# A change to a kernel

A Trainium2 kernel in raw Bass. Each change is traced through the code before it is run; then its result is given, and at the end why.

## The inputs

From the reference program:

~~~python
kernel_name = 'mk_adaln_attn_ffn_d2_seqx_r4_374d90'
~~~

The reference program's inputs, by name, type and shape:

~~~text
x: float32 [4, 512, 512]
fside_BxSxS_0: float32 [4, 512, 512]
cond_512: float32 [4, 128]
L0_cond_w: float32 [512]
L0_cond_u: float32 [512]
L0_attn_in_proj_w: float32 [2368, 512]
L0_attn_conv_w: float32 [1280, 4]
L0_attn_dt_bias: float32 [64]
L0_attn_A_log: float32 [64]
L0_attn_D: float32 [64]
L0_attn_norm_w: float32 [1024]
L0_attn_out_proj_w: float32 [512, 1024]
L0_cond2_w: float32 [512]
L0_cond2_u: float32 [512]
L0_ffn_w1: float32 [2048, 512]
L0_ffn_w2: float32 [512, 2048]
L1_cond_w: float32 [512]
L1_cond_u: float32 [512]
L1_attn_Wq: float32 [512, 2048]
L1_attn_Wk: float32 [512, 512]
L1_attn_Wv: float32 [512, 512]
L1_attn_Wo: float32 [2048, 512]
L1_cond2_w: float32 [512]
L1_cond2_u: float32 [512]
L1_ffn_W: float32 [512, 512]
L1_ffn_ln_w: float32 [512]
L1_ffn_ln_b: float32 [512]
~~~

## The kernel

This version passes the check below. Parts that the changes do not touch are left out, as marked.

~~~python
from contextlib import ExitStack
import numpy as np
import concourse.bass as bass
from concourse import mybir
F32 = mybir.dt.float32
BF16 = mybir.dt.bfloat16
ALU = mybir.AluOpType
ACT = mybir.ActivationFunctionType
AX = mybir.AxisListType
P = 128
B, S, C = 4, 512, 512
CT = C // P
TT = S // P
# ... lines 14 to 18 left out
INNER = 4 * C
QH, KVH, HD = 32, 8, 64
# ... lines 21 to 23 left out
EXP_LN = "natural_log_exp_and_others"
# ... lines 25 to 35 left out
class Cond:
    def __init__(self, nc, work, xs, setup, which, x_dram, mid=None):
        self.nc, self.setup, self.which, self.cin, self.xs, self.x_dram = nc, setup, which, setup.cin, xs, x_dram
        self.mid = self.cin if mid is None else mid
        self.slots = r = work.shape[1] // 6
        self.f, self.ek, self.e, self.ekv, self.nb, self.db = (work[:, r * i:r * i + r, :] for i in range(6))
        self.ve, self.df, self.nf = self.f, self.ek, self.ekv
        self.past = B * (which - setup.first)
        (self.x_landed, self.clamped, self.exps, self.products, self.scanned, self.sums, self.den_ready, self.inverse,
         self.sigmoid, self.ready, self.order, self.quotient, self.ln_done, *self.f_landed) = setup.cond_sems
    def sync_x(self, sp, b):
        sp.dma_start(self.xs[:, :, :], self.x_dram[b, :, :].rearrange("(j p) t -> p j t", p=P)).then_inc(self.x_landed, 16)
    def sync(self, sp, b):
        n = b + self.past
        for j in range(CT):
# ... lines 51 to 62 stand in the diff
            act.wait_ge(self.clamped, n * 8 + 2 * j + 2)
            nc.scalar.activation(self.ek[:, q, :], self.ek[:, q, :], ACT.Exp).then_inc(self.exps, 1)
            yield
            nc.scalar.activation(self.e[:, q, :], self.e[:, q, :], ACT.Exp).then_inc(self.exps, 1)
            yield
        def inverse(j):
            q = j % self.slots
            act.wait_ge(self.den_ready, n * 4 + j + 1)
            nc.scalar.activation(self.df[:, q, :], self.df[:, q, :], ACT.Ln).then_inc(self.ln_done, 1)
            yield
# ... lines 73 to 84 stand in the diff
            if j < CT:
# ... lines 86 to 97 stand in the diff
            yield
            pool.wait_ge(self.products, n * 12 + 3 * j + 2)
            nc.gpsimd.tensor_tensor(self.ve[:, q, :], self.e[:, q, :], self.f[:, q, :], ALU.mult).then_inc(self.products, 1)
            yield
        def sums(j):
            q = j % self.slots
            pool.wait_ge(self.scanned, n * 16 + 4 * j + 1)
            nc.gpsimd.tensor_tensor(self.db[:, q, :], self.db[:, q, :], self.e[:, q, :], ALU.add).then_inc(self.sums, 1)
            yield
            pool.wait_ge(self.scanned, n * 16 + 4 * j + 2)
# ... lines 108 to 119 stand in the diff
            if j < CT:
                yield from products(j)
            if j >= lag:
                yield from sums(j - lag)
    def gate_vector(self, v, b, tiles=range(CT)):
        n = b + self.past
        for j in tiles:
# ... lines 127 to 138 stand in the diff
            nc.vector.tensor_scalar(self.ek[:, q, :], self.f[:, q, :], 30.0, None, ALU.min).then_inc(self.clamped, 1)
            nc.vector.tensor_scalar(self.e[:, q, :], self.f[:, q, :], setup.u[:, w, j:j + 1], 30.0, ALU.add, ALU.min).then_inc(self.clamped, 1)
        def finish(j):
            q = j % self.slots
            v.wait_ge(self.inverse, n * 4 + j + 1)
            nc.vector.scalar_tensor_tensor(out=self.mid[:, j, :], in0=self.nf[:, q, :], scalar=setup.gain[:, one],
                                           in1=self.df[:, q, :], op0=ALU.mult, op1=ALU.mult).then_inc(self.quotient, 1)
            yield
# ... lines 147 to 149 left out
        def scan(j, out, x, back):
# ... lines 151 to 153 left out
            nc.vector.tensor_tensor_scan(out[:, q, way], decay, x[:, q, way], 0.0, ALU.mult, ALU.add).then_inc(self.scanned, 1)
        def sums(j):
            q = j % self.slots
            v.wait_ge(self.sums, n * 8 + 2 * j + 2)
            v.wait_ge(self.scanned, n * 16 + 4 * j + 4)
            nc.vector.tensor_tensor(self.df[:, q, :], self.df[:, q, :], self.db[:, q, :], ALU.add).then_inc(self.order, 1)
            yield
            nc.vector.tensor_tensor(self.nf[:, q, :], self.nf[:, q, :], self.nb[:, q, :], ALU.add).then_inc(self.order, 1)
            v.wait_ge(self.order, n * 8 + 2 * j + 2)
            nc.vector.tensor_scalar(self.df[:, q, :], self.df[:, q, :], 1e-8, None, ALU.max).then_inc(self.den_ready, 1)
            yield
        def scans(j):
            v.wait_ge(self.exps, n * 8 + 2 * j + 2)
            scan(j, self.db, self.ek, True)
            yield
            v.wait_ge(self.products, n * 12 + 3 * j + 1)
            scan(j, self.nb, self.ekv, True)
            yield
            v.wait_ge(self.products, n * 12 + 3 * j + 2)
            v.wait_ge(self.scanned, n * 16 + 4 * j + 1)
            scan(j, self.df, self.ek, False)
            yield
            v.wait_ge(self.scanned, n * 16 + 4 * j + 2)
            scan(j, self.nf, self.ekv, False)
            yield
# ... lines 179 to 189 stand in the diff
                yield
                yield from middle(j)
                yield from finish(j)
        else:
            for j in range(CT + 2):
                if j >= 2:
                    yield from finish(j - 2)
                if j < CT:
                    clamp(j)
                    yield
                if 1 <= j <= CT:
                    yield from middle(j - 1)
def whole(part):
    for _ in part:
        pass
def some(part, count):
    for _ in range(count):
        next(part, None)
class Ahead:
    def __init__(self, cond, b):
        self.cond, self.b = cond, b
# ... lines 211 to 215 left out
class Consts:
    pass
def setup_phase(nc, ctx, a):
    k = Consts()
# ... lines 220 to 226 stand in the diff
    k.u = ctx.enter_context(nc.sbuf_tensor("u", [P, 4, CT], F32))
    k.decay = ctx.enter_context(nc.sbuf_tensor("decay", [P, 4, CT, B], F32))
    k.cin = ctx.enter_context(nc.sbuf_tensor("cin", [P, CT, S], F32))
    k.f_dram = a["fT"]
    k.gain = ctx.enter_context(nc.sbuf_tensor("gain", [P, B], F32))
    with ExitStack() as c:
        w = c.enter_context(nc.sbuf_tensor("w", [P, 4 * CT], F32))
        cond = c.enter_context(nc.sbuf_tensor("condT", [P, B], F32))
# ... lines 235 to 237 left out
        landed, ones, summed, sig, dec, done, first = (c.enter_context(nc.semaphore(f"setup_{n}"))
                                                for n in ("landed", "ones", "summed", "sig", "dec", "done", "first"))
        with nc.Block() as block:
# ... lines 241 to 261 left out
            def _(v):
                nc.vector.memset(k.ones[:, :], 1.0).then_inc(ones, 1)
                v.wait_ge(sig, 1)
                nc.vector.tensor_scalar(k.gain[:, :], tf[:, :], 0.2, 0.8, ALU.mult, ALU.add).then_inc(first, 1)
                nc.vector.tensor_scalar(half[:, :], tf[:, :], 0.5, 0.5, ALU.mult, ALU.add).then_inc(first, 1)
                v.wait_ge(first, 2)
# ... lines 268 to 273 left out
def mamba_phase(nc, a, k, x_in, x_out):
    with ExitStack() as c:
        def sb(n, shape, dt=F32):
            return c.enter_context(nc.sbuf_tensor("m_" + n, shape, dt))
        def sem(n):
            return c.enter_context(nc.semaphore("m_" + n))
# ... lines 280 to 299 left out
        work = sb("work", [P, 20, S])
# ... lines 301 to 328 left out
        cond = Cond(nc, work[:, 14:20, :], work[:, 0:4, :], k, 0, x_in)
        after = k.last > 1 and Cond(nc, work[:, 14:20, :], work[:, 0:4, :], k, 1, x_out)
# ... lines 331 to 333 left out
        pe_in, pe_bt, pe_dt, pe_xt1, pe_cb, pe_cd, pe_st, pe_xt2, pe_yo, pe_ex, pe_seg, pe_yd, pe_ssq, pe_out = (
            sem("pe_" + n) for n in "in bt dt xt1 cb cd st xt2 yo ex seg yd ssq out".split())
        pe_z = sem("pe_z")
        act_evac, act_silu, act_dt, act_exp, act_ex, act_sq, act_rinv, act_zs, act_w, act_neg = (
            sem("act_" + n) for n in "evac silu dt exp ex sq rinv zs w neg".split())
# ... lines 339 to 349 left out
        def _(sp):
# ... lines 351 to 357 left out
            def batch(b, ahead):
# ... lines 359 to 397 left out
        def _(pe):
            pe.wait_ge(win_landed, 16)
            pe.wait_ge(pool_init, 3)
            def batch(b, ahead):
# ... lines 402 to 411 left out
                order = [10] + list(range(10))
# ... lines 413 to 522 left out
        def _(act):
            first = cond0.scalar(act, 0)
# ... lines 525 to 530 left out
            def batch(b, ahead):
                later = ahead.cond.scalar(act, ahead.b) if ahead else iter(())
# ... lines 533 to 607 left out
        def _(pool):
# ... lines 609 to 612 left out
            def batch(b, ahead):
                pool.wait_ge(dv_cdsb, b + 1)
                for n in range(1, NCH - 1):
                    pool.wait_ge(dv_st, b * 14 + 2 * n)
                    nc.gpsimd.tensor_tensor(prev[:, n, :].rearrange("p (h e) -> p h e", h=HEADS),
                                            prev[:, n - 1, :].rearrange("p (h e) -> p h e", h=HEADS),
                                            cd[:, n, :].unsqueeze(2).broadcast_to([P, HEADS, HP]), ALU.mult).then_inc(pool_st, 1)
                later = ahead.cond.gpsimd(pool, ahead.b) if ahead else iter(())
                def finish(m):
                    pool.wait_ge(dv_y, b * HT + m + 1)
                    pool.wait_ge(act_xd, b * HT + m + 1)
                    nc.gpsimd.tensor_tensor(yts[m % 2], yts[m % 2], xc[:, m, :], ALU.add).then_inc(pool_yt, 1)
                    pool.wait_ge(act_zs, b * HT + m + 1)
                    pool.wait_ge(pool_yt, b * HT + m + 1)
                    nc.gpsimd.tensor_tensor(y[:, m, :], y[:, m, :], yts[m % 2], ALU.mult).then_inc(pool_y, 1)
                for n in range(HT * TT):
                    if n % TT == 0 and n:
                        finish(n // TT - 1)
                    if n >= FIRST:
                        some(later, (0, 3, 0, 0, 2, 0, 0)[(n - FIRST) % TILE])
                whole(later)
                finish(HT - 1)
            passes(pool, batch, cond, after)
        @block.vector
        def _(v):
# ... lines 638 to 649 left out
            def batch(b, ahead):
                later = ahead.cond.vector(v, ahead.b) if ahead else iter(())
# ... lines 652 to 709 left out
                for n in range(NCH - 1):
                    for h in range(2):
# ... lines 712 to 715 left out
                        else:
                            v.wait_ge(pool_st, b * 6 + n)
                            nc.vector.tensor_tensor(dst, dst, bank[2 + 2 * (n % 2) + h][:, :], ALU.add).then_inc(dv_st, 1)
                yl = Link(v, dv_yorder, HT, b * HT)
                for m in range(HT):
# ... lines 721 to 743 left out
                    nc.vector.tensor_tensor(yts[m % 2].rearrange("p (t q l) -> p t q l", q=2, l=CHUNK),
                                            diag[:, :, 0:TT * CHUNK].rearrange("p q (t l) -> p t q l", l=CHUNK),
                                            t1[:, :].rearrange("p (t q l) -> p t q l", q=2, l=CHUNK), ALU.add).then_inc(dv_y, 1)
# ... lines 747 to 750 left out
                for o in range(CT):
# ... lines 752 to 755 left out
                    nc.vector.tensor_tensor(xres[:, o % 2, :], xres[:, o % 2, :], tmp, ALU.add).then_inc(dv_res, 1)
# ... lines 757 to 760 left out
def quantized_weight(nc, v, link, w, wq, scale, cols=2048):
    n = w.shape[1]
    for i in range(0, n, cols):
        part = w[:, i:i + cols]
        link(nc.vector.tensor_scalar(part, part, scale, ROUND, ALU.mult, ALU.add))
        link(nc.vector.tensor_scalar(part, part, ROUND + 1.0, ROUND - 1.0, ALU.min, ALU.max))
        link(nc.vector.tensor_scalar(wq[:, i:i + cols], part, ROUND, None, ALU.subtract))
def ffn0_phase(nc, a, k, x_in, x_out):
    with ExitStack() as c:
        def sb(n, shape, dt=F32):
            return c.enter_context(nc.sbuf_tensor("f_" + n, shape, dt))
# ... lines 772 to 782 stand in the diff
        h = sb("h", [P, 2, INNER])
        hqt = sb("hqt", [P, 2, INNER], BF16)
        hq = sb("hq", [P, 2, IT, P], BF16)
        sc = sb("sc", [P, 2, 2, 10])
        halfpow = sb("halfpow", [P, 1])
        sqj = sb("sqj", [P, INNER], BF16)
        sqx = sb("sqx", [P, C], BF16)
        yo = sb("yo", [P, 2, C])
# ... lines 791 to 796 left out
        cond = Cond(nc, work, xs, k, 1, x_in, mid=mid)
        after = k.last > 2 and Cond(nc, work, xs, k, 2, x_out, mid=mid)
        w_landed, res_in, stored = sem("w_landed"), sem("res_in"), sem("stored")
        pe_sum, pe_x, pe_xq, pe_m1, pe_hq, pe_m2, pe_o = (sem("pe_" + n) for n in "sum x xq m1 hq m2 o".split())
        act_gelu, act_xq, act_y, act_first = (sem("act_" + n) for n in "gelu xq y first".split())
        pool_half = sem("pool_half")
# ... lines 803 to 808 stand in the diff
        @block.sync
        def _(sp):
# ... lines 811 to 822 stand in the diff
                sp.wait_ge(dv_o, b * TT + TT)
                apart(sp, k)
                sp.dma_start(x_out[b, :, :].rearrange("(j p) t -> p j t", p=P), xres[:, :, :]).then_inc(stored, 16)
                sp.wait_ge(stored, b * 16 + 16)
                apart(sp, k)
            passes(sp, batch, cond, after)
        @block.tensor
        def _(pe):
            pe.wait_ge(dv_wsum, 2)
            nc.tensor.matmul(x_ps[:, 0:2], k.ones[:, :], wsc[:, 0:2], start=True, stop=True).then_inc(pe_sum, 1)
            pe.wait_ge(dv_w, NW)
            def batch(b, ahead):
                def tokens(t):
                    if t == 0:
                        pe.wait_ge(cond.ready, (b + cond.past) * CT + CT)
                    pe.wait_ge(dv_xt, b * TT + t)
                    for j in range(CT):
                        mm = nc.tensor.transpose(x_ps[:, j * P:(j + 1) * P], cin[:, j, t * P:(t + 1) * P], k.ident[:, :])
                    mm.then_inc(pe_x, 1)
                def up(t):
# ... lines 843 to 849 left out
                    for o in range(4):
                        n = 4 * t + o
                        if n >= 2:
                            pe.wait_ge(act_first, b * 16 + n - 1)
                        else:
                            pe.wait_ge(act_first, b * 16)
# ... lines 856 to 859 left out
                def down(t):
# ... lines 861 to 870 left out
                    for i in range(IT):
                        mm = nc.tensor.matmul(m2_ps[:, :], hq[:, q, i, :], w2q[:, i, :], start=(i == 0), stop=(i == IT - 1))
                    mm.then_inc(pe_m2, 1)
                def out(t):
                    pe.wait_ge(act_y, b * TT + t + 1)
                    pe.wait_ge(dv_o, b * TT + t)
                    for j in range(CT):
# ... lines 878 to 888 stand in the diff
                out(TT - 1)
            passes(pe, batch, cond, after)
        @block.scalar
# ... lines 892 to 904 stand in the diff
                    for o in range(4):
                        n = 4 * t + o
                        act.wait_ge(pe_m1, b * 16 + n + 1)
                        if o == 0 and t >= 2:
                            act.wait_ge(dv_hq, b * TT + t - 1)
                        nc.scalar.activation(h[:, q, o * 512:(o + 1) * 512], m1_ps[n % 2][:, :], ACT.Gelu, scale=sc[:, q, 0, 8:9]).then_inc(act_first, 1)
                    act.wait_ge(act_first, b * 16 + 4 * t + 4)
                    nc.scalar.activation(h[:, q, :], h[:, q, :], ACT.Gelu).then_inc(act_gelu, 1)
                    act.wait_ge(act_gelu, b * TT + t + 1)
                    nc.scalar.activation(sqj[:, :], h[:, q, :], ACT.Square, accum_out=sc[:, q, 1, 0:1]).then_inc(act_ss[1], 1)
                def last(t):
                    act.wait_ge(pe_m2, b * TT + t + 1)
                    act.wait_ge(dv_scale[1], b * TT + t + 1)
# ... lines 918 to 931 stand in the diff
        @block.gpsimd
        def _(pool):
# ... lines 934 to 963 stand in the diff
                wl(nc.vector.tensor_scalar(wsc[:, 2 + i:3 + i], x_ps[:, i:i + 1], 1.0 / (C * INNER), 1e-5, ALU.mult, ALU.max))
                wl(nc.vector.reciprocal(wsc[:, 4 + i:5 + i], wsc[:, 2 + i:3 + i]))
                wl(nc.vector.tensor_scalar(wsc[:, 6 + i:7 + i], wsc[:, 2 + i:3 + i], 1.0 / 127.0, None, ALU.mult))
# ... lines 967 to 973 stand in the diff
                    s = [sc[:, q, i, x:x + 1] for x in range(10)]
                    link(nc.vector.tensor_reduce(s[3], src, AX.X, ALU.max, apply_absolute_value=True))
                    v.wait_ge(act_ss[i], b * TT + t + 1)
                    nc.vector.tensor_scalar(s[1], s[0], 1e-24, None, ALU.max).then_inc(dv_ss[i], 1)
# ... lines 978 to 981 left out
                    link(nc.vector.reciprocal(s[6], s[5]))
                    link(nc.vector.tensor_scalar(s[7], s[6], 127.0, s[4], ALU.mult, ALU.mult))
                    nc.vector.tensor_scalar(s[8], s[5], wsc[:, 6 + i:7 + i], None, ALU.mult).then_inc(dv_scale[i], 1)
                    link(nc.vector.tensor_scalar(rounded, src, s[7], ROUND, ALU.mult, ALU.add))
# ... lines 986 to 991 stand in the diff
                    quantize(t, 0, xr[:, t % 2, :], C, xr[:, t % 2, :], xqt[:, t % 2, :], dv_xq)
                def second(t):
# ... lines 994 to 999 stand in the diff
                def last(t):
                    v.wait_ge(pe_o, b * TT + t + 1)
                    if t == 0:
                        v.wait_ge(res_in, b * 16 + 16)
# ... lines 1004 to 1026 stand in the diff
        def sb(n, shape, dt=F32):
            return c.enter_context(nc.sbuf_tensor("a_" + n, shape, dt))
        def sem(n):
            return c.enter_context(nc.semaphore("a_" + n))
        NP_ = 6
        LAG = 4
        NS = 2 * QT * TT
        wq, wk, wv, wo = sb("wq", [P, CT, QH * HD]), sb("wk", [P, CT, C]), sb("wv", [P, CT, C]), sb("wo", [P, QT, C])
# ... lines 1035 to 1040 left out
        work = sb("work", [P, 12 + NP_, S])
# ... lines 1042 to 1051 left out
        cond = Cond(nc, cwork, xs, k, 2, x_in)
        after = k.last > 3 and Cond(nc, cwork, xs, k, 3, x_out)
        w_landed, res_in, stored = sem("w_landed"), sem("res_in"), sem("stored")
# ... lines 1055 to 1057 left out
        pe_qkv, pe_s, pe_t, pe_o, pe_out = (sem("pe_" + n) for n in "qkv s t o out".split())
        act_qkv, act_exp, act_o = (sem("act_" + n) for n in "qkv exp o".split())
        pool_rot, pool_p, pool_zero = (sem("pool_" + n) for n in "rot p zero".split())
        dv_cos, dv_rot, dv_k, dv_max, dv_inv, dv_pt, dv_res = (sem("dv_" + n) for n in "cos rot k max inv pt res".split())
        block = c.enter_context(nc.Block())
        @block.sync
        def _(sp):
            sp.dma_start(cos[:, :], a["cos"]).then_inc(w_landed, 16)
            sp.dma_start(sin[:, :], a["sin"]).then_inc(w_landed, 16)
            sp.dma_start(causal[:, :], a["causal"]).then_inc(w_landed, 16)
# ... lines 1068 to 1070 left out
            def batch(b, ahead):
# ... lines 1072 to 1101 left out
        def _(pe):
            pe.wait_ge(w_landed, 3 * 16)
            pe.wait_ge(pool_zero, 1)
            def batch(b, ahead):
                for n in range(24):
                    if n % 4 == 0 and n <= 8:
                        pe.wait_ge(big_landed[n // 4], 16)
                    if n == 0:
                        pe.wait_ge(cond.ready, (b + cond.past) * CT + CT)
# ... lines 1111 to 1173 left out
        def _(act):
# ... lines 1175 to 1179 left out
            def batch(b, ahead):
                later = ahead.cond.scalar(act, ahead.b) if ahead else iter(())
# ... lines 1182 to 1195 left out
                for n in range(NS):
# ... lines 1197 to 1202 left out
                    nc.scalar.activation(probs[:, n % NP_, 0:w], bank[n % 3][:, 0:w], ACT.Exp, bias=nmax[:, n % 8:n % 8 + 1],
                                         accum_out=total[:, n % 8:n % 8 + 1]).then_inc(act_exp, 1)
# ... lines 1205 to 1214 left out
        def _(pool):
# ... lines 1216 to 1219 left out
            def batch(b, ahead):
                later = ahead.cond.gpsimd(pool, ahead.b) if ahead else iter(())
                for g in range(5):
                    for i in range(4):
                        pool.wait_ge(swap[g % 2], b * (192, 128)[g % 2] + 64 * (g // 2) + 64)
                        nc.gpsimd.tensor_tensor(swapped[g % 2][:, i, :], swapped[g % 2][:, i, :], sin[:, :], ALU.mult).then_inc(pool_rot, 1)
                for n in range(NS):
                    w = (n % TT + 1) * P
                    pool.wait_ge(dv_inv, b * NS + n + 1)
                    apart(pool, k)
                    nc.gpsimd.tensor_scalar(probs[:, n % NP_, 0:w], probs[:, n % NP_, 0:w], total[:, n % 8:n % 8 + 1], 1.0,
                                            ALU.mult, ALU.mult).then_inc(pool_p, 1)
                    if n >= FIRST and (n - FIRST) % TILE in (6, 8, 10, 17, 19):
                        next(later, None)
                whole(later)
            passes(pool, batch, cond, after)
        @block.vector
        def _(v):
# ... lines 1238 to 1242 left out
            def batch(b, ahead):
                later = ahead.cond.vector(v, ahead.b) if ahead else iter(())
                for g in range(5):
                    v.wait_ge(swap[g % 2], b * (192, 128)[g % 2] + 64 * (g // 2) + 64)
                    for i in range(4):
# ... lines 1248 to 1252 left out
                        if g == 0:
                            for h in range(2):
                                r = slice(64 * h, 64 * h + 64)
                                nc.vector.tensor_tensor(keys[r, 2 * i + h, :], kraw[r, i, :], swapped[0][r, i, :], ALU.add).then_inc(dv_k, 1)
                        else:
                            nc.vector.tensor_tensor(src, src, swapped[g % 2][:, i, :], ALU.add).then_inc(dv_rot, 1)
                def largest(n):
                    w = (n % TT + 1) * P
                    v.wait_ge(pe_s, b * NS + n + 1)
                    nc.vector.tensor_reduce(nmax[:, n % 8:n % 8 + 1], bank[n % 3][:, 0:w], AX.X, ALU.max, negate=True).then_inc(dv_max, 1)
                def inverse(n):
                    v.wait_ge(act_exp, b * NS + n + 1)
                    nc.vector.reciprocal(total[:, n % 8:n % 8 + 1], total[:, n % 8:n % 8 + 1]).then_inc(dv_inv, 1)
# ... lines 1266 to 1282 left out
                for o in range(CT):
# ... lines 1284 to 1286 left out
                    nc.vector.tensor_tensor(xres[:, o, :], xres[:, o, :], bank[o % 2][:, :], ALU.add).then_inc(dv_res, 1)
# ... lines 1288 to 1290 left out
def ffn1_phase(nc, a, k, x_in, x_out):
    with ExitStack() as c:
        def sb(n, shape, dt=F32):
            return c.enter_context(nc.sbuf_tensor("l_" + n, shape, dt))
        def sem(n):
            return c.enter_context(nc.semaphore("l_" + n))
        w = sb("w", [P, CT, C])
        ln = sb("ln", [P, 2, CT])
        wsc = sb("wsc", [P, 4])
# ... lines 1300 to 1302 left out
        work = sb("work", [P, 12, S])
# ... lines 1304 to 1308 left out
        cond, after = Cond(nc, work, xs, k, 3, x_in, mid=mid), None
        w_landed, res_in, stored = sem("w_landed"), sem("res_in"), sem("stored")
        pe_sum, pe_mean, pe_var, pe_out = (sem("pe_" + n) for n in "sum mean var out".split())
        act_sq, act_rstd, act_xn = (sem("act_" + n) for n in "sq rstd xn".split())
        dv_w, dv_wsum, dv_xc, dv_xn, dv_res, dv_const = (sem("dv_" + n) for n in "w wsum xc xn res const".split())
        block = c.enter_context(nc.Block())
        NW = 2 + 3
        @block.sync
        def _(sp):
# ... lines 1318 to 1320 left out
            sp.dma_start(w[:, :, :], a["wf"]).then_inc(w_landed, 16)
            sp.dma_start(ln[:, 0, :], a["lnw"]).then_inc(w_landed, 16)
            sp.dma_start(ln[:, 1, :], a["lnb"]).then_inc(w_landed, 16)
            def batch(b, ahead):
                if ahead:
                    sp.wait_ge(cond.ready, (b + cond.past) * CT + CT)
                    apart(sp, k)
                    ahead.cond.sync_x(sp, ahead.b)
                    ahead.cond.sync(sp, ahead.b)
                sp.dma_start(xres[:, :, :], x_in[b, :, :].rearrange("(j p) t -> p j t", p=P)).then_inc(res_in, 16)
                sp.wait_ge(dv_res, b * CT + CT)
                apart(sp, k)
                sp.dma_start(x_out[b, :, :].rearrange("(j p) t -> p j t", p=P), xres[:, :, :]).then_inc(stored, 16)
                sp.wait_ge(stored, b * 16 + 16)
                apart(sp, k)
            passes(sp, batch, cond, after)
        @block.tensor
        def _(pe):
            pe.wait_ge(dv_wsum, 1)
            nc.tensor.matmul(bank[0][:, 0:1], k.ones[:, :], wsc[:, 0:1], start=True, stop=True).then_inc(pe_sum, 1)
            pe.wait_ge(dv_w, NW)
            pe.wait_ge(dv_const, 2)
            def batch(b, ahead):
                pe.wait_ge(dv_xc, b * CT)
                for j in range(CT):
                    pe.wait_ge(cond.ready, (b + cond.past) * CT + j + 1)
                    mm = nc.tensor.matmul(bank[0][:, :], mean_of[:, :], cin[:, j, :], start=(j == 0), stop=(j == CT - 1))
                mm.then_inc(pe_mean, 1)
                for j in range(CT):
                    pe.wait_ge(act_sq, b * CT + j + 1)
                    mm = nc.tensor.matmul(bank[1][:, :], mean_of[:, :], sq[:, j, :], start=(j == 0), stop=(j == CT - 1))
                mm.then_inc(pe_var, 1)
                pe.wait_ge(act_xn, b * CT + CT)
                pe.wait_ge(dv_res, b * CT)
                for o in range(CT):
                    for j in range(CT):
                        mm = nc.tensor.matmul(bank[2 + o][:, :], w[:, j, o * P:(o + 1) * P], cin[:, j, :], start=(j == 0), stop=(j == CT - 1))
                    mm.then_inc(pe_out, 1)
            passes(pe, batch, cond, after)
        @block.scalar
        def _(act):
            if k.first == 3:
                cond.gate_scalar(act, 0)
                whole(cond.scalar(act, 0))
# ... lines 1365 to 1371 stand in the diff
                some(later, 4)
                act.wait_ge(pe_var, b + 1)
                nc.scalar.activation(rstd[:, :], bank[1][:, :], ACT.Ln, bias=eps[:, 0:1]).then_inc(act_rstd, 1)
                act.wait_ge(act_rstd, b * 2 + 1)
                nc.scalar.activation(rstd[:, :], rstd[:, :], ACT.Exp, scale=-0.5).then_inc(act_rstd, 1)
                for j in range(CT):
                    act.wait_ge(dv_xn, b * CT + j + 1)
                    nc.scalar.activation(cin[:, j, :], cin[:, j, :], ACT.Identity, scale=ln[:, 0, j:j + 1], bias=ln[:, 1, j:j + 1]).then_inc(act_xn, 1)
                whole(later)
                if ahead:
                    ahead.cond.gate_scalar(act, ahead.b)
            passes(act, batch, cond, after)
        @block.gpsimd
        def _(pool):
            if k.first == 3:
# ... lines 1387 to 1393 stand in the diff
            nc.vector.memset(mean_of[:, :], 1.0 / C).then_inc(dv_const, 1)
            nc.vector.memset(eps[:, :], 1e-5).then_inc(dv_const, 1)
            if k.first == 3:
                whole(cond.vector(v, 0))
                cond.gate_vector(v, 0)
            v.wait_ge(w_landed, 48)
            flat = w[:, :, :].rearrange("p k n -> p (k n)")
            nc.vector.tensor_reduce(wsc[:, 0:1], flat, AX.X, ALU.add, apply_absolute_value=True).then_inc(dv_wsum, 1)
            wl = Link(v, dv_w, NW, 0)
            v.wait_ge(pe_sum, 1)
            wl(nc.vector.tensor_scalar(wsc[:, 1:2], bank[0][:, 0:1], 1.0 / (C * C), None, ALU.mult))
            wl(nc.vector.reciprocal(wsc[:, 2:3], wsc[:, 1:2]))
# ... lines 1406 to 1412 stand in the diff
                    nc.vector.tensor_tensor(cin[:, j, :], cin[:, j, :], bank[0][:, :], ALU.subtract).then_inc(dv_xc, 1)
                some(later, 10)
                v.wait_ge(act_rstd, b * 2 + 2)
                for j in range(CT):
                    nc.vector.tensor_tensor(cin[:, j, :], cin[:, j, :], rstd[:, :], ALU.mult).then_inc(dv_xn, 1)
                some(later, 6)
                some(later, 10)
                v.wait_ge(res_in, b * 16 + 16)
                for o in range(CT):
                    v.wait_ge(pe_out, b * CT + o + 1)
                    nc.vector.tensor_tensor(xres[:, o, :], xres[:, o, :], bank[2 + o][:, :], ALU.add).then_inc(dv_res, 1)
                    if o == 1:
                        whole(later)
                if ahead:
                    ahead.cond.gate_vector(v, ahead.b)
# ... lines 1428 to 1431 left out
        k.first, k.last = first, last
# ... lines 1433 to 1469 left out
def laid_out(i):
    f = lambda n: np.asarray(i[n])
    t = lambda x: np.ascontiguousarray(x)
    pairs = f("L1_attn_Wq").reshape(C, KVH // 2, 2, QH // KVH, HD).transpose(0, 1, 3, 2, 4).reshape(C, QH * HD)
# ... lines 1474 to 1483 left out
        "w1T": tiles(f("L0_ffn_w1").T), "w2T": tiles(f("L0_ffn_w2").T),
        "wq": tiles(pairs), "wk": tiles(f("L1_attn_Wk")), "wv": tiles(f("L1_attn_Wv")), "wo": tiles(pairo),
        "wf": tiles(f("L1_ffn_W")), "lnw": columns(f("L1_ffn_ln_w")), "lnb": columns(f("L1_ffn_ln_b")),
# ... lines 1487 to 1498 left out
~~~

## The check

Each version is built for the chip and then run in the instruction-level simulator with its race detector on. The run must end, and the outputs must be finite and agree with the reference within bounds. A version can fail by a data race, a semaphore race, a deadlock, NaN or inf, wrong values, a read of memory that it has not written, or a refusal by the build. The simulator fills memory that was never written with NaN and refuses most reads of bytes that still belong to an earlier tile.

## Change 1, to the kernel above

~~~diff
--- before.py
+++ after.py
@@ -51,12 +51,12 @@
             if j >= self.slots:
                 sp.wait_ge(self.sums, n * 8 + 2 * (j - self.slots + 1))
                 apart(sp, self.setup)
-            sp.dma_start(self.f[:, j % self.slots, :], self.setup.f_dram[b, j * P:(j + 1) * P, :]).then_inc(self.f_landed[j % 2], 16)
+            sp.dma_start(self.f[:, j % self.slots, :], self.setup.f_dram[b, j * P:(j + 1) * P, :]).then_inc(self.f_landed[j], 16)
     def gate_scalar(self, act, b):
         act.wait_ge(self.x_landed, (b + self.past) * 16 + 16)
         self.nc.scalar.activation(self.xs[:, :, :], self.xs[:, :, :], ACT.Sigmoid).then_inc(self.sigmoid, 1)
         self.nc.scalar.preload_act_table_set(EXP_LN)
-    def scalar(self, act, b, pairs=False):
+    def scalar(self, act, b, group=0):
         nc, n = self.nc, b + self.past
         def exps(j):
             q = j % self.slots
@@ -73,12 +73,11 @@
             act.wait_ge(self.ln_done, n * 4 + j + 1)
             nc.scalar.activation(self.df[:, q, :], self.df[:, q, :], ACT.Exp, scale=-1.0).then_inc(self.inverse, 1)
             yield
-        if pairs:
-            for j in range(0, CT, 2):
-                yield from exps(j)
-                yield from exps(j + 1)
-                yield from inverse(j)
-                yield from inverse(j + 1)
+        if group:
+            for j in range(0, CT, group):
+                for step in (exps, inverse):
+                    for i in range(j, j + group):
+                        yield from step(i)
             return
         lag = self.slots - 1
         for j in range(CT + lag):
@@ -86,12 +85,12 @@
                 yield from exps(j)
             if j >= lag:
                 yield from inverse(j - lag)
-    def gpsimd(self, pool, b, pairs=False):
+    def gpsimd(self, pool, b, group=0):
         nc, n = self.nc, b + self.past
         def products(j):
             q = j % self.slots
             pool.wait_ge(self.exps, n * 8 + 2 * j + 2)
-            pool.wait_ge(self.f_landed[j % 2], n * 32 + 16 * (j // 2) + 16)
+            pool.wait_ge(self.f_landed[j], n * 16 + 16)
             nc.gpsimd.tensor_tensor(self.ekv[:, q, :], self.ek[:, q, :], self.f[:, q, :], ALU.mult).then_inc(self.products, 1)
             yield
             nc.gpsimd.tensor_tensor(self.e[:, q, :], self.e[:, q, :], self.ek[:, q, :], ALU.subtract).then_inc(self.products, 1)
@@ -108,12 +107,11 @@
             pool.wait_ge(self.products, n * 12 + 3 * j + 3)
             nc.gpsimd.tensor_tensor(self.nb[:, q, :], self.nb[:, q, :], self.ve[:, q, :], ALU.add).then_inc(self.sums, 1)
             yield
-        if pairs:
-            for j in range(0, CT, 2):
-                yield from products(j)
-                yield from products(j + 1)
-                yield from sums(j)
-                yield from sums(j + 1)
+        if group:
+            for j in range(0, CT, group):
+                for step in (products, sums):
+                    for i in range(j, j + group):
+                        yield from step(i)
             return
         lag = self.slots - 1
         for j in range(CT + lag):
@@ -127,12 +125,12 @@
             v.wait_ge(self.sigmoid, n + 1)
             v.wait_ge(self.quotient, n * 4 + j + 1)
             self.nc.vector.tensor_tensor(self.cin[:, j, :], self.mid[:, j, :], self.xs[:, j, :], ALU.mult).then_inc(self.ready, 1)
-    def vector(self, v, b, pairs=False):
+    def vector(self, v, b, group=0):
         nc, setup, w, n = self.nc, self.setup, self.which, b + self.past
         one = bass.ds(b, 1) if not isinstance(b, int) else slice(b, b + 1)
         def clamp(j):
             q = j % self.slots
-            v.wait_ge(self.f_landed[j % 2], n * 32 + 16 * (j // 2) + 16)
+            v.wait_ge(self.f_landed[j], n * 16 + 16)
             if j >= self.slots:
                 v.wait_ge(self.sums, n * 8 + 2 * (j - self.slots) + 2)
                 v.wait_ge(self.quotient, n * 4 + j - self.slots + 1)
@@ -179,11 +177,11 @@
         def middle(j):
             yield from scans(j)
             yield from sums(j)
-        if pairs:
-            for j in range(0, CT, 2):
+        if group:
+            for j in range(0, CT, group):
                 for step in (clamp_, scans, sums, finish):
-                    yield from step(j)
-                    yield from step(j + 1)
+                    for i in range(j, j + group):
+                        yield from step(i)
         elif self.slots == 1:
             for j in range(CT):
                 clamp(j)
@@ -220,7 +218,7 @@
     k.apart = {e.engine: ctx.enter_context(nc.semaphore(f"apart_{n}"))
                for n, e in (("sync", nc.sync), ("tensor", nc.tensor), ("gpsimd", nc.gpsimd))}
     k.cond_sems = [ctx.enter_context(nc.semaphore(f"cond_{n}")) for n in (
-        "x_landed clamped exps products scanned sums den_ready inverse sigmoid ready order quotient ln_done f_landed0 f_landed1").split()]
+        "x_landed clamped exps products scanned sums den_ready inverse sigmoid ready order quotient ln_done f_landed0 f_landed1 f_landed2 f_landed3").split()]
     k.ident = ctx.enter_context(nc.sbuf_tensor("ident", [P, P], F32))
     k.identb = ctx.enter_context(nc.sbuf_tensor("identb", [P, P], BF16))
     k.ones = ctx.enter_context(nc.sbuf_tensor("ones", [P, P], F32))
@@ -772,11 +770,12 @@
         def sem(n):
             return c.enter_context(nc.semaphore("f_" + n))
         IT = INNER // P
-        w = [sb("w1", [P, CT * INNER]), sb("w2", [P, IT * C])]
+        wf = sb("wf", [P, 2, CT * INNER])
+        w = [wf[:, 0, :], wf[:, 1, :]]
         w1q, w2q = sb("w1q", [P, CT, INNER], BF16), sb("w2q", [P, IT, C], BF16)
         wsc = sb("wsc", [P, 8])
         cin = k.cin
-        work = sb("work", [P, 12, S])
+        work = wf[:, :, :].rearrange("p i (n e) -> p (i n) e", e=S)[:, 0:24, :]
         xr = sb("xr", [P, 2, C])
         xqt = sb("xqt", [P, 2, C], BF16)
         xq = sb("xq", [P, 2, CT, P], BF16)
@@ -803,6 +802,7 @@
         act_ss, pool_n, dv_ss, dv_scale = ([sem(n + "0"), sem(n + "1")] for n in ("act_ss", "pool_n", "dv_ss", "dv_scale"))
         dv_w, dv_wsum, dv_xq, dv_xt, dv_hq, dv_ht, dv_o, dv_order = (
             sem("dv_" + n) for n in "w wsum xq xt hq ht o order".split())
+        ACT_PIECES, POOL_PIECES, DVE_PIECES = (0, 3), (0, 6, 3, 3, 4, 4, 0, 0), (4, 0, 0, 8, 0, 8, 8, 0)
         block = c.enter_context(nc.Block())
         NW = 2 * (3 + 3 * 4)
         NQ = (1 + 5 + 2) * 2
@@ -811,12 +811,15 @@
             if k.first == 1:
                 cond.sync_x(sp, 0)
                 cond.sync(sp, 0)
-            sp.dma_start(w[0][:, :], a["w1T"].rearrange("p k n -> p (k n)")).then_inc(w_landed, 16)
-            sp.dma_start(w[1][:, :], a["w2T"].rearrange("p k n -> p (k n)")).then_inc(w_landed, 16)
+                sp.wait_ge(cond.ready, CT)
+            sp.dma_start(w[0], a["w1T"].rearrange("p k n -> p (k n)")).then_inc(w_landed, 16)
+            sp.dma_start(w[1], a["w2T"].rearrange("p k n -> p (k n)")).then_inc(w_landed, 16)
             def batch(b, ahead):
                 if ahead:
                     sp.wait_ge(cond.ready, (b + cond.past) * CT + CT)
                     apart(sp, k)
+                    if isinstance(b, int) and b == 0:
+                        sp.wait_ge(dv_w, NW)
                     ahead.cond.sync_x(sp, ahead.b)
                     ahead.cond.sync(sp, ahead.b)
                 sp.dma_start(xres[:, :, :], x_in[b, :, :].rearrange("(j p) t -> p j t", p=P)).then_inc(res_in, 16)
@@ -878,11 +881,13 @@
                         mm = nc.tensor.transpose(o_ps[:, j * P:(j + 1) * P], yo[:, t % 2, j * P:(j + 1) * P], k.ident[:, :])
                     mm.then_inc(pe_o, 1)
                 tokens(0)
+                tokens(1)
                 up(0)
                 for t in range(TT):
                     if t + 1 < TT:
-                        tokens(t + 1)
                         up(t + 1)
+                    if t + 2 < TT:
+                        tokens(t + 2)
                     down(t)
                     if t:
                         out(t - 1)
@@ -892,13 +897,14 @@
         def _(act):
             if k.first == 1:
                 cond.gate_scalar(act, 0)
-                whole(cond.scalar(act, 0))
-            def batch(b, ahead):
-                later = ahead.cond.scalar(act, ahead.b, pairs=True) if ahead else iter(())
+                whole(cond.scalar(act, 0, group=4))
+            def batch(b, ahead):
+                later = ahead.cond.scalar(act, ahead.b, group=4) if ahead else iter(())
+                def square(t):
+                    act.wait_ge(dv_xt, b * TT + t + 1)
+                    nc.scalar.activation(sqx[:, :], xr[:, t % 2, :], ACT.Square, accum_out=sc[:, t % 2, 0, 0:1]).then_inc(act_ss[0], 1)
                 def first(t):
                     q = t % 2
-                    act.wait_ge(dv_xt, b * TT + t + 1)
-                    nc.scalar.activation(sqx[:, :], xr[:, q, :], ACT.Square, accum_out=sc[:, q, 0, 0:1]).then_inc(act_ss[0], 1)
                     act.wait_ge(pe_xq, b * TT + t + 1)
                     nc.scalar.copy(xq[:, q, :, :].rearrange("p j e -> p (j e)"), xq_ps[:, 0:C]).then_inc(act_xq, 1)
                     act.wait_ge(dv_scale[0], b * TT + t + 1)
@@ -918,14 +924,18 @@
                     if t >= 2:
                         act.wait_ge(pe_o, b * TT + t - 1)
                     nc.scalar.activation(yo[:, t % 2, :], m2_ps[:, :], ACT.Copy, scale=sc[:, t % 2, 1, 8:9]).then_inc(act_y, 1)
+                square(0)
+                square(1)
                 first(0)
                 for t in range(TT):
+                    if ahead and t in ACT_PIECES:
+                        nc.scalar.preload_act_table_set(EXP_LN)
+                        some(later, 8)
                     if t + 1 < TT:
                         first(t + 1)
+                    if t + 2 < TT:
+                        square(t + 2)
                     last(t)
-                    if ahead:
-                        nc.scalar.preload_act_table_set(EXP_LN)
-                        some(later, 4)
                 if ahead:
                     ahead.cond.gate_scalar(act, ahead.b)
             passes(act, batch, cond, after)
@@ -934,30 +944,30 @@
             nc.gpsimd.memset(halfpow[:, :], 0.5).then_inc(pool_half, 1)
             pool.wait_ge(pool_half, 1)
             if k.first == 1:
-                whole(cond.gpsimd(pool, 0))
-            def batch(b, ahead):
-                later = ahead.cond.gpsimd(pool, ahead.b, pairs=True) if ahead else iter(())
+                whole(cond.gpsimd(pool, 0, group=4))
+            def batch(b, ahead):
+                later = ahead.cond.gpsimd(pool, ahead.b, group=4) if ahead else iter(())
                 def norm(t, i):
                     pool.wait_ge(dv_ss[i], b * TT + t + 1)
                     nc.gpsimd.tensor_tensor(sc[:, t % 2, i, 2:3], sc[:, t % 2, i, 1:2], halfpow[:, :], ALU.pow).then_inc(pool_n[i], 1)
                 norm(0, 0)
+                norm(1, 0)
                 for t in range(TT):
-                    if t + 1 < TT:
-                        norm(t + 1, 0)
-                    if t % 2:
-                        some(later, 6)
                     norm(t, 1)
-                    if t % 2:
-                        some(later, 4)
+                    some(later, POOL_PIECES[2 * t])
+                    if t + 2 < TT:
+                        norm(t + 2, 0)
+                    some(later, POOL_PIECES[2 * t + 1])
+                whole(later)
             passes(pool, batch, cond, after)
         @block.vector
         def _(v):
             if k.first == 1:
-                whole(cond.vector(v, 0))
+                whole(cond.vector(v, 0, group=4))
                 cond.gate_vector(v, 0)
             v.wait_ge(w_landed, 32)
             for i in range(2):
-                nc.vector.tensor_reduce(wsc[:, i:i + 1], w[i][:, :], AX.X, ALU.add, apply_absolute_value=True).then_inc(dv_wsum, 1)
+                nc.vector.tensor_reduce(wsc[:, i:i + 1], w[i], AX.X, ALU.add, apply_absolute_value=True).then_inc(dv_wsum, 1)
             wl = Link(v, dv_w, NW, 0)
             v.wait_ge(pe_sum, 1)
             for i, wq in enumerate((w1q, w2q)):
@@ -967,7 +977,7 @@
                 quantized_weight(nc, v, wl, w[i], wq[:, :, :].rearrange("p k n -> p (k n)"), wsc[:, 4 + i:5 + i])
             wl.close()
             def batch(b, ahead):
-                later = ahead.cond.vector(v, ahead.b, pairs=True) if ahead else iter(())
+                later = ahead.cond.vector(v, ahead.b, group=4) if ahead else iter(())
                 link = Link(v, dv_order, NQ * TT, b * NQ * TT)
                 def quantize(t, i, src, n, rounded, whole, done):
                     q = t % 2
@@ -986,6 +996,8 @@
                     link(nc.vector.tensor_scalar(rounded, rounded, ROUND + 127.0, ROUND - 128.0, ALU.min, ALU.max))
                     nc.vector.tensor_scalar(whole, rounded, ROUND, None, ALU.subtract).then_inc(done, 1)
                 def first(t):
+                    if t >= 2:
+                        v.wait_ge(act_first, b * 16 + 4 * t - 4)
                     v.wait_ge(pe_x, b * TT + t + 1)
                     nc.vector.tensor_copy(xr[:, t % 2, :], x_ps[:, :]).then_inc(dv_xt, 1)
                     v.wait_ge(dv_xt, b * TT + t + 1)
@@ -994,6 +1006,8 @@
                     q = t % 2
                     v.wait_ge(act_gelu, b * TT + t + 1)
                     quantize(t, 1, h[:, q, :], INNER, h[:, q, :], hqt[:, q, :], dv_hq)
+                def placed(t):
+                    q = t % 2
                     for i in range(2):
                         v.wait_ge(pe_hq, b * 2 * TT + 2 * t + i + 1)
                         nc.vector.tensor_copy(hq[:, q, 8 * i:8 * i + 8, :].rearrange("p j e -> p (j e)"), hq_ps[i][:, :]).then_inc(dv_ht, 1)
@@ -1004,23 +1018,22 @@
                     nc.vector.tensor_tensor(xres[:, :, t * P:(t + 1) * P], xres[:, :, t * P:(t + 1) * P],
                                             o_ps[:, :].rearrange("p (j e) -> p j e", j=CT), ALU.add).then_inc(dv_o, 1)
                 first(0)
+                first(1)
                 for t in range(TT):
-                    if t + 1 < TT:
-                        first(t + 1)
-                    if t % 2 == 0:
-                        some(later, 2 if t == 0 else 4)
-                    else:
-                        some(later, 8)
+                    some(later, DVE_PIECES[2 * t])
                     second(t)
-                    if t % 2:
-                        some(later, 4)
+                    if t + 2 < TT:
+                        first(t + 2)
+                    placed(t)
+                    some(later, DVE_PIECES[2 * t + 1])
                     if t:
                         last(t - 1)
+                    if t == TT - 1:
+                        whole(later)
+                        if ahead:
+                            ahead.cond.gate_vector(v, ahead.b)
                 last(TT - 1)
                 link.close()
-                whole(later)
-                if ahead:
-                    ahead.cond.gate_vector(v, ahead.b)
             passes(v, batch, cond, after)
 def attn_phase(nc, a, k, x_in, x_out):
     with ExitStack() as c:
@@ -1365,7 +1378,7 @@
             act.wait_ge(w_landed, 48)
             act.wait_ge(dv_const, 2)
             def batch(b, ahead):
-                later = ahead.cond.scalar(act, ahead.b, pairs=True) if ahead else iter(())
+                later = ahead.cond.scalar(act, ahead.b, group=2) if ahead else iter(())
                 for j in range(CT):
                     act.wait_ge(dv_xc, b * CT + j + 1)
                     nc.scalar.activation(sq[:, j, :], cin[:, j, :], ACT.Square).then_inc(act_sq, 1)
@@ -1387,7 +1400,7 @@
                 whole(cond.gpsimd(pool, 0))
             def batch(b, ahead):
                 if ahead:
-                    whole(ahead.cond.gpsimd(pool, ahead.b, pairs=True))
+                    whole(ahead.cond.gpsimd(pool, ahead.b, group=2))
             passes(pool, batch, cond, after)
         @block.vector
         def _(v):
@@ -1406,7 +1419,7 @@
             quantized_weight(nc, v, wl, flat, flat, wsc[:, 2:3])
             wl.close()
             def batch(b, ahead):
-                later = ahead.cond.vector(v, ahead.b, pairs=True) if ahead else iter(())
+                later = ahead.cond.vector(v, ahead.b, group=2) if ahead else iter(())
                 v.wait_ge(pe_mean, b + 1)
                 for j in range(CT):
                     v.wait_ge(cond.ready, (b + cond.past) * CT + j + 1)
~~~

### Trace

1. The hunks in order.
- `sync`: f DMA increments `f_landed[j]`, not `[j % 2]`.
- `scalar`, `gpsimd`, `vector`: `pairs` becomes `group`; f waits become `f_landed[j], n * 16 + 16`.
- `cond_sems`: two more semaphores.
- ffn0 buffers: `wf` replaces `w1` and `w2`; `work` becomes 24 rows of `wf`.
- ffn0 sync: waits on `cond.ready` and `dv_w`.
- ffn0 tensor: `tokens` runs two ahead.
- ffn0 scalar: `square` is split from `first`; `last` follows `square(t + 2)`; pieces at t = 0 and 3.
- ffn0 gpsimd: new norm order and pieces.
- ffn0 vector: an `act_first` wait, `placed` split from `second`, new pieces, `gate_vector` before `last(TT - 1)`.
- ffn1: `group=2`.

2. `f_landed`. The names list now ends in f_landed0 to f_landed3, and `*self.f_landed` takes four. Each n adds 16 once to each j, so the target `n * 16 + 16` means n+1 complete DMAs. Can two DMAs on one semaphore be in flight? The next n is started only after `cond.ready` for the current n, which follows the clamp's wait. The Trainium skill states that only the full 16 means landed, and each semaphore has one DMA in flight. `past` carries the count across phases, all of which use this class.

3. Slots. `wf` is [128, 2, 8192] fp32, 64 KiB per partition, the size of the two old tensors; the old 24 KiB `work` goes away. Rearranged, it is 32 rows of 512, of which 24 are used; `slots` = 4. The fields are f 0-3, ek 4-7, e 8-11, ekv 12-15, nb 16-19, db 20-23. Rows 0-15 lie on w1 and 16-23 on w2. With CT = 4, `j >= self.slots` is never true, and no sync or clamp wait inside one n is needed because each j owns its slot.

4. Does weight loading destroy gate data when `k.first == 1`? The new `sp.wait_ge(cond.ready, CT)` needs four `gate_vector` results, each after `quotient`. Those follow every scan, sum and inverse, and the Pool and ACT accesses feed them through `sums`, `products` and `inverse`. The work rows are dead by then. The Vector block runs `whole(cond.vector)` and `gate_vector` before waiting for `w_landed`, so no cycle. In other starts this gate was computed in the previous phase's memory.

5. Does gate data for batch 1 overwrite weights still being quantised? SP waits `dv_w, NW` at b = 0. NW = 2 * (3 + 3 * 4) = 30; per weight three links plus 8192/2048 = 4 pieces of three, 15, so two weights give 30. Only Vector reads w after loading, the reductions included, and all precede that count. Writes to ek, e and the rest follow `f_landed`, so they follow it too. The wait stands under `isinstance(b, int) and b == 0`; `passes` is left out, so whether b = 0 is a Python integer is not shown. The form suggests a peeled first batch. This access is not closed on print.

6. Reuse of work for the next n: SP waits `cond.ready` for the current batch, which by step 4 is after the last use.

7. Buffers of the token pipeline. `first(t)` for t ≥ 2 writes `xr`, `xqt` and `sc[:, q, 0]` of t-2. Gelu of t-2 reads `sc[..., 8:9]`; `act_first` must reach 4(t-2)+4 = 4t-4, exactly the new wait (t = 2: 4; t = 3: 8). That also implies the up matmuls of t-2, hence their transposes of `xqt`. `xr` is read by `square(t-2)`, whose `act_ss[0]` the earlier quantize awaited. Are `square(0)` and `square(1)`, adjacent writers of `sqx`, unordered? `square(1)` waits `dv_xt` 2, and Vector's `first(1)` follows `first(0)`, which waited `act_ss[0]` 1. They are chained. The next batch's `first(0)` and `first(1)` follow `second(3)`'s wait for `act_gelu` 4, so the missing wait is harmless.

8. Deadlock, batch b counted from 0. PE: tokens 0, 1, up 0, up 1, tokens 2, down 0, up 2, tokens 3, down 1, out 0, up 3, down 2, out 1, down 3, out 2, out 3. DVE: first 0, first 1, 4 clamps, second 0, first 2, placed 0, second 1, first 3, placed 1, 8 scans, last 0, second 2, placed 2, 8 scans, last 1, 8 sums, second 3, placed 3, last 2, finishes, gate, last 3. ACT: square 0, 1, first 0, 8 exps, first 1, square 2, last 0, first 2, square 3, last 1, first 3, last 2, 8 inverses, last 3, sigmoid.
`first(2)` on DVE needs tokens 2, hence up 1, hence ACT `first(1)`, which needs exps, which need the 4 clamps already issued. It then needs `square(2)`, which waits only for DVE's own earlier `dv_xt` 3. `placed(0)` needs down 0, after tokens 2, which needs `dv_xt` 2. ACT `last(0)` needs m2 of 0, after `placed(0)`. `first(3)` needs tokens 3, after up 2, after ACT `first(2)`, which needs `dv_hq` 1. All met. The inner waits of up and down at their left-out lines are unchanged.

9. Pool: norm(0,0), norm(1,0), norm(0,1), norm(2,0), 6 products, norm(1,1), 3, norm(3,0), 3, norm(2,1), 4 sums, 4 sums, norm(3,1). Three yields per product give 12, two per sum give 8. `norm(2,0)` precedes the first products. Sums 0 and 1 need `scanned` n*16+6, within the 8 scans after `placed(1)`; sums 2 and 3 need 14, within those after `placed(2)`, before which `norm(2,1)` and `norm(3,0)` are done. DVE sums need Pool `sums` up to 8, then `second(3)` needs `norm(3,1)`, next on Pool. No cycle.

10. The tail. ACT inverses need `den_ready` from DVE sums, which precede `second(3)` and need nothing later from ACT. ACT `last(3)` needs down 3, after `placed(3)`. `gate_vector` needs the sigmoid after `last(3)`; that waits only on PE's down 3 and `pe_o` 2 (out 1). Moving the gate before DVE `last(3)` therefore blocks nothing. It writes `cin`, whose readers, tokens 0 to 3, are complete by `pe_x` 4, awaited in `first(3)`. Tokens of the next batch wait for `ready`.

11. Group order inside Vector: all scans, then all sums, then all finishes with j rising, so targets such as `4 * j + 4` and `order` 2j+2 stay in count order. ffn1's `group=2` reproduces the former pair order. `sc[:, q, 1, 8:9]` read by `last(t)` is overwritten by `second(t+2)` only after `act_gelu` t+3, which ACT issues after `last(t)`; the Trainium skill gives ACT strict FIFO.

12. Weighing: no cycle, bad count or illegal operand was found. The riskiest new access is batch 1's f DMA into rows 0-3 over w1, closed by `sp.wait_ge(dv_w, NW)` provided b = 0 is peeled. Forecast: it passes, with that left-out loop as the remaining risk of a data race.

Verdict before the run: it passes the check (chance of passing: 77 in 100).

### Result

The version passed the check.

## Why change 1 passed

A near version failed with a semaphore race:

~~~text
SemaphoreRace: DVE (I-9062) waits for semaphore $116 cond_f_landed0 >= 176, which can be met by SP (I-7204) (incremented it to 176) and also by SP (I-7206) (incremented it to 192): on hardware the wait may pass after either.
~~~

From that version to this one (the hunks that bear on the fault; 3 others are left out):

~~~diff
--- before.py
+++ after.py
@@ -52,5 +52,5 @@
                 sp.wait_ge(self.sums, n * 8 + 2 * (j - self.slots + 1))
                 apart(sp, self.setup)
-            sp.dma_start(self.f[:, j % self.slots, :], self.setup.f_dram[b, j * P:(j + 1) * P, :]).then_inc(self.f_landed[j % 2], 16)
+            sp.dma_start(self.f[:, j % self.slots, :], self.setup.f_dram[b, j * P:(j + 1) * P, :]).then_inc(self.f_landed[j], 16)
     def gate_scalar(self, act, b):
         act.wait_ge(self.x_landed, (b + self.past) * 16 + 16)
@@ -91,5 +91,5 @@
             q = j % self.slots
             pool.wait_ge(self.exps, n * 8 + 2 * j + 2)
-            pool.wait_ge(self.f_landed[j % 2], n * 32 + 16 * (j // 2) + 16)
+            pool.wait_ge(self.f_landed[j], n * 16 + 16)
             nc.gpsimd.tensor_tensor(self.ekv[:, q, :], self.ek[:, q, :], self.f[:, q, :], ALU.mult).then_inc(self.products, 1)
             yield
@@ -131,5 +131,5 @@
         def clamp(j):
             q = j % self.slots
-            v.wait_ge(self.f_landed[j % 2], n * 32 + 16 * (j // 2) + 16)
+            v.wait_ge(self.f_landed[j], n * 16 + 16)
             if j >= self.slots:
                 v.wait_ge(self.sums, n * 8 + 2 * (j - self.slots) + 2)
@@ -219,5 +219,5 @@
                for n, e in (("sync", nc.sync), ("tensor", nc.tensor), ("gpsimd", nc.gpsimd))}
     k.cond_sems = [ctx.enter_context(nc.semaphore(f"cond_{n}")) for n in (
-        "x_landed clamped exps products scanned sums den_ready inverse sigmoid ready order quotient ln_done f_landed0 f_landed1").split()]
+        "x_landed clamped exps products scanned sums den_ready inverse sigmoid ready order quotient ln_done f_landed0 f_landed1 f_landed2 f_landed3").split()]
     k.ident = ctx.enter_context(nc.sbuf_tensor("ident", [P, P], F32))
     k.identb = ctx.enter_context(nc.sbuf_tensor("identb", [P, P], BF16))
~~~

The easiest break is the f load. Change 1 gives ffn0's `work` 24 rows, so `slots` is 4 and `if j >= self.slots:` never holds for j = 0 to 3. SP then issues all four loads of one n with no wait between them. In the kernel before the change the slot count there was 2, and the load for j = 2 waited on `sums` of j = 0, which come after both waits on the load for j = 0.

The near version kept two semaphores: j = 0 and j = 2 shared `f_landed[0]`. For n = 5 the wait for j = 0 is 5 * 32 + 16 = 176, and the load for j = 2 raises it to 192. Those are the two values in the message; the waiting DVE instruction is likely the clamp of j = 0, since the message names no source line.

The deciding rule is in the message (one wait that two increments can meet). The Trainium skill's DMA page agrees: engines finish independently, so another load's early increments can fill the count.

`.then_inc(self.f_landed[j], 16)` with waits at `n * 16 + 16` leaves one load per semaphore. The next n's load follows `cond.ready`, after both readers' waits. A chip run of the near version: not run.

The trace in hindsight. The forecast was right. Step 2 decided it: one load per `f_landed[j]`, target `n * 16 + 16`, next n behind `cond.ready`; step 3 supplies the reason two semaphores no longer serve, `j >= self.slots` never true.

Step 10 is false where it says `last(3)` "waits only on PE's down 3 and `pe_o` 2 (out 1)": the printed `last` also has `act.wait_ge(dv_scale[1], b * TT + t + 1)`, count 4 in batch 0. DVE's `second(3)` supplies it before the gate, so no cycle follows.

Step 5's doubt about `isinstance(b, int) and b == 0` rested on the left-out `passes`; the pass shows no race there in the simulator. Step 8 leaned on left-out waits in `up` and `down`.

To carry over. When a change raises a buffer's slot count so that a wait between loads no longer runs, check how many loads can then be in flight on each completion semaphore, and that each load a wait does not count is ordered after that wait or after the loads it counts.
